# A change to a kernel

A Trainium2 kernel in raw Bass. Each change is traced through the code before it is run; then its result is given, and at the end why.

## The inputs

From the reference program:

~~~python
kernel_name = 'mk_rec_standalone_d1_rec_r8_666160'
_drawn_inputs = setup_inputs
def setup_inputs(seed: int=0):
    np.random.seed(seed)
    _w = jnp.asarray
    def _rec_inputs():
        import jax
        import jax.numpy as jnp
        _rk = jax.random.key(seed)
        r_x_ids = jax.random.randint(jax.random.fold_in(_rk, 1), (12500,), 0, 12500, jnp.int32)
        return r_x_ids
    r_x_ids = _rec_inputs()
    def _L0_rec_setup():
        import jax, jax.numpy as jnp
        import numpy as np
        N = 12500
        E = 400000
        D = 128
        NEG_SLOPE = 0.2
        def _spmm(row, col, vals, x):
            msg = vals[:, None] * x[col]
            return jax.ops.segment_sum(msg, row, num_segments=N)
        def _layer(x_prev, row, col, vals, W_a, b_a, W_b, b_b):
            h = _spmm(row, col, vals, x_prev)
            z = (h + x_prev) @ W_a.T + b_a + h * x_prev @ W_b.T + b_b
            return jnp.where(z >= 0, z, NEG_SLOPE * z)
        key = jax.random.key(seed)
        ks = jax.random.split(key, 16)
        x_ids = jnp.arange(N, dtype=jnp.int64) if jax.config.jax_enable_x64 else jnp.arange(N, dtype=jnp.int32)
        row = jax.random.randint(ks[0], (E,), 0, N)
        col = jax.random.randint(ks[1], (E,), 0, N)
        vals = jax.random.uniform(ks[2], (E,), dtype=jnp.float32)
        def xavier(k, shape):
            fan_in, fan_out = (shape[1], shape[0])
            limit = float(np.sqrt(6.0 / (fan_in + fan_out)))
            return jax.random.uniform(k, shape, jnp.float32, -limit, limit)
        emb = xavier(ks[3], (N, D))
        inp = {'x_ids': x_ids, 'row': row, 'col': col, 'vals': vals, 'emb': emb}
        names = ['W1_1', 'W1_2', 'W2_1', 'W2_2', 'W3_1', 'W3_2']
        for i, nm in enumerate(names):
            inp[nm] = xavier(ks[4 + i], (D, D))
            inp['b' + nm[1:]] = jnp.zeros((D,), jnp.float32)
        return inp
    _L0_rec_all = _L0_rec_setup()
    _L0_rec_in = {k: v for k, v in _L0_rec_all.items() if k in ('row', 'col', 'vals', 'emb', 'W1_1', 'b1_1', 'W1_2', 'b1_2', 'W2_1', 'b2_1', 'W2_2', 'b2_2', 'W3_1', 'b3_1', 'W3_2', 'b3_2')}
    del _L0_rec_all
    return {'r_x_ids': r_x_ids, 'L0_rec_row': _L0_rec_in['row'], 'L0_rec_col': _L0_rec_in['col'], 'L0_rec_vals': _L0_rec_in['vals'], 'L0_rec_emb': _L0_rec_in['emb'], 'L0_rec_W1_1': _L0_rec_in['W1_1'], 'L0_rec_b1_1': _L0_rec_in['b1_1'], 'L0_rec_W1_2': _L0_rec_in['W1_2'], 'L0_rec_b1_2': _L0_rec_in['b1_2'], 'L0_rec_W2_1': _L0_rec_in['W2_1'], 'L0_rec_b2_1': _L0_rec_in['b2_1'], 'L0_rec_W2_2': _L0_rec_in['W2_2'], 'L0_rec_b2_2': _L0_rec_in['b2_2'], 'L0_rec_W3_1': _L0_rec_in['W3_1'], 'L0_rec_b3_1': _L0_rec_in['b3_1'], 'L0_rec_W3_2': _L0_rec_in['W3_2'], 'L0_rec_b3_2': _L0_rec_in['b3_2']}
def setup_inputs(seed=0):
    import zlib
    import numpy as np
    out = dict(_drawn_inputs(seed))
    spreads = {'L0_rec_b1_1': (0.0, 0.1),
     'L0_rec_b1_2': (0.0, 0.1),
     'L0_rec_b2_1': (0.0, 0.1),
     'L0_rec_b2_2': (0.0, 0.1),
     'L0_rec_b3_1': (0.0, 2.0),
     'L0_rec_b3_2': (0.0, 2.0)}
    factors = {'L0_rec_W1_2': 64.0}
    for name, (base, spread) in spreads.items():
        noise = np.random.default_rng([zlib.crc32(name.encode()), seed]).standard_normal(out[name].shape)
        drawn = base * np.exp(spread * noise) if base else spread * noise
        out[name] = jnp.asarray(drawn.astype(out[name].dtype))
    for name, factor in factors.items():
        out[name] = (out[name] * factor).astype(out[name].dtype)
    return out
~~~

## The kernel

This version passes the check below. Parts that the changes do not touch are left out, as marked.

~~~python
from contextlib import ExitStack
import concourse.bass as bass
from concourse import mybir
F32 = mybir.dt.float32
BF16 = mybir.dt.bfloat16
I32 = mybir.dt.int32
ALU = mybir.AluOpType
ACT = mybir.ActivationFunctionType
AX = mybir.AxisListType
P = 128
N = 12500
E = 400000
D = 128
LAYERS = 3
SLOPE = 0.2
DMA = 16
BLK = 250
NB = N // BLK
HALF = BLK // 2
COLS = E // P
GRP = 5
RING = 4
STEP = GRP * RING
TILES = -(-(COLS + NB) // STEP) * STEP
# ... lines 25 to 36 stand in the diff
XOUT = XGROUPS // XR
ROUND = 12582912.0
def graph_layers(nc, ids, row, col, vals, emb, weights, biases, out):
    ctx = ExitStack()
    with ctx:
        def sb(name, shape, dt=F32):
# ... lines 43 to 105 stand in the diff
        LANE_BANKS = [(0, BANKL), (1, BANKL), (2, LANES - 2 * BANKL)]
        const_ready = sem("const_ready")
        edges_in = sem("edges_in")
        ids_in = sem("ids_in")
        w_in = sem("w_in")
        zero_filled = sem("zero_filled")
# ... lines 112 to 133 stand in the diff
        recs_in = sem("recs_in")
        x0_idx = sem("x0_idx")
        x0_got = [sem(f"x0_got{q}") for q in range(XR)]
        x0_turned = sem("x0_turned")
        x0_kept = sem("x0_kept")
        x0_stored = [sem(f"x0_stored{q}") for q in range(XR)]
# ... lines 140 to 146 left out
        prod_ready = sem("prod_ready")
        blk_zeroed = sem("blk_zeroed")
        zconst_ready = sem("zconst_ready")
        z_ready = sem("z_ready")
        low_ready = sem("low_ready")
        new_ready = sem("new_ready")
# ... lines 153 to 162 stand in the diff
            g = nc.gpsimd
# ... lines 164 to 177 stand in the diff
                   allow_small_or_imprecise_dtypes=True).then_inc(const_ready, 1)
            g.iota(iota_t[:, :], pattern=[[1, TAB // P]], base=0, channel_multiplier=TAB // P,
                   allow_small_or_imprecise_dtypes=True).then_inc(const_ready, 1)
            pool.sem_inc(hist_done, HISTCREDIT)
            pool.sem_inc(x0_kept, 1)
            pool.sem_inc(part_ready, READYCREDIT)
            pool.sem_inc(part_added, ADDCREDIT)
            def taken_up():
                pool.sem_inc(pool_groups, 1)
            with pool.Fori(0, XOUT) as j:
                for q in range(XR):
                    pool.wait_ge(x0_idx, j * XR + (q + 1))
                    taken_up()
                    for k in range(q * XG, q * XG + XG):
                        pool.indirect_dma_start(
                            out=xg[0:HALF, k, :], out_offset=None, in_=emb,
# ... lines 194 to 210 stand in the diff
                with pool.Fori(0, STEPS) as i:
                    for gr in range(RING):
                        pool.wait_ge(idx_ready, la * GROUPS + i * RING + (gr + 1))
                        taken_up()
                        for k in range(gr * GRP, gr * GRP + GRP):
                            pool.indirect_dma_start(
                                out=xg[:, k, :], out_offset=None, in_=x_now,
                                in_offset=bass.IndirectOffsetOnAxis(ap=idx[:, k:k + 1], axis=0),
                            ).then_inc(gathered[gr], DMA)
                pool.wait_ge(part_added, ADDCREDIT + la * TILES + TILES)
# ... lines 221 to 233 left out
        def _(sp):
# ... lines 235 to 238 left out
            for k, w in enumerate(weights):
                sp.dma_start(w_raw[:, k, :], w).then_inc(w_in, DMA)
            for k, b in enumerate(biases):
                sp.dma_start(bias[0:1, 1 + k % 2, k // 2, :], b.rearrange("(a d) -> a d", a=1)).then_inc(w_in, DMA)
            sp.wait_ge(zeros_ready, 1)
            fill = sorted_edges.rearrange("(p t) c -> p (t c)", p=P)
            for k in range(4):
                sp.dma_start(fill[:, k * ZW:(k + 1) * ZW], zeros[:, 0:ZW]).then_inc(zero_filled, DMA)
            x0_out = out.rearrange("(n k r) f -> n r k f", k=XG, r=HALF)
            x0_now = x_now.rearrange("(n k r) f -> n r k f", k=XG, r=HALF)
            with sp.Fori(0, XOUT) as j:
                for q in range(XR):
                    sp.wait_ge(x0_got[q], j * (XG * DMA) + XG * DMA)
                    sp.dma_start(x0_out[bass.ds(j * XR + q, 1), :, :, 0:D].rearrange("a r k f -> (a r) k f"),
# ... lines 253 to 265 stand in the diff
            with sp.Fori(0, LAYERS) as la:
                with sp.Fori(0, NB // 2) as j:
                    for q in range(2):
                        sp.wait_ge(new_ready, la * NB + j * 2 + (q + 1))
                        sp.dma_start(
                            new_out[bass.ds(j * 2 + q, 1), bass.ds(la + 1, 1), :, :, :].rearrange("a b r h d -> (a b r) h d"),
                            x_new[q]).then_inc(stored[q], DMA)
                        sp.dma_start(new_now[bass.ds(j * 2 + q, 1), :, :, :].rearrange("a r h d -> (a r) h d"),
                                     x_new[q]).then_inc(stored[q], DMA)
            for q in range(2):
                sp.wait_ge(stored[q], LAYERS * (NB // 2) * 2 * DMA)
        @block.scalar
        def _(act):
# ... lines 279 to 281 left out
            def x0_index(col0, q):
                s.activation(idx[0:HALF, q * XG:q * XG + XG], ids_t[:, col0], ACT.Copy).then_inc(x0_idx, 1)
            def x0_keep(n, count):
                act.wait_ge(x0_turned, count)
                s.activation(xT[:, bass.ds(n * (XG * HALF), XG * HALF)], ps[:, 3, 0:XG * HALF], ACT.Copy).then_inc(x0_kept, 1)
            for n in range(XR - 1):
                x0_index(slice(n * XG, n * XG + XG), n)
            x0_keep(0, 1)
            x0_index(slice((XR - 1) * XG, XR * XG), XR - 1)
            with act.Fori(0, XOUT - 1) as j:
                for q in range(XR):
                    x0_keep(j * XR + (q + 1), j * XR + (q + 2))
                    act.wait_ge(x0_stored[q], j * (2 * DMA) + 2 * DMA)
# ... lines 295 to 319 stand in the diff
                    for q in range(2):
                        act.wait_ge(z_ready, n + (q + 1))
                        if not first:
                            act.wait_ge(new_ready, n + (q - 1))
                        s.activation(low[q], zps[q], ACT.Copy, scale=SLOPE).then_inc(low_ready, 1)
                    if first:
                        act.wait_ge(zconst_ready, la + 1)
                    for q in range(2):
                        blk = bass.ds(j * (2 * BLK) + q * BLK, BLK)
                        s.activation(hT[:, blk], zero_blk, ACT.Copy).then_inc(blk_zeroed, 1)
# ... lines 330 to 337 left out
        def _(pe):
            t = nc.tensor
            pe.wait_ge(const_ready, CONSTS)
            pe.wait_ge(w_in, 4 * LAYERS * DMA)
            for k in range(2 * LAYERS):
                last = t.transpose(ps[:, 5 + k // 4, (k % 4) * D:(k % 4 + 1) * D], w_raw[:, k, :], ident[:, :])
            last.then_inc(w_turned, 1)
            pe.wait_ge(ids_float, 1)
            t.transpose(ps[0:HALF, 7, 0:N // HALF], ids_f[:, :], ident[0:N // HALF, 0:N // HALF]).then_inc(ids_turned, 1)
# ... lines 347 to 357 stand in the diff
            with pe.Fori(0, XOUT) as j:
                for q in range(XR):
                    for r in range(SR):
                        hist(j * (XR * SR) + (q * SR + r), r)
                    pe.wait_ge(x0_got[q], j * (XG * DMA) + XG * DMA)
                    pe.wait_ge(x0_kept, j * XR + (q + 1))
# ... lines 364 to 384 stand in the diff
                    for gr in range(RING):
                        n = la * GROUPS + i * RING
                        pe.wait_ge(gathered[gr], la * (STEPS * GRP * DMA) + i * (GRP * DMA) + GRP * DMA)
                        pe.wait_ge(sel_ready, n + (gr + 1))
                        pe.wait_ge(part_added, la * TILES + i * STEP + (gr + 1) * GRP)
                        for k in range(GRP):
                            last = t.matmul(part[(gr % 2) * GRP + k], xg[:, gr * GRP + k, :],
                                            sel[:, (gr % 2) * GRP + k, :], start=True, stop=True)
                        last.then_inc(part_ready, 1)
                def dense_pair(j, first):
                    n = la * NB + j * 2
                    for q in range(2):
# ... lines 397 to 400 left out
                        for h in range(2):
                            rows = slice(h * HALF, (h + 1) * HALF)
                            t.matmul(zps[q][:, h, :], sumT[q][:, rows], w_sb[:, bass.ds(la, 1), 0, :].rearrange("p a d -> p (a d)"), start=True, stop=False)
                            t.matmul(zps[q][:, h, :], prodT[q][:, rows], w_sb[:, bass.ds(la, 1), 1, :].rearrange("p a d -> p (a d)"), start=False, stop=False)
                            last = t.matmul(zps[q][:, h, :], ones_f[0:1, 0:HALF], bias[0:1, 0, bass.ds(la, 1), :].rearrange("p a d -> p (a d)"),
                                            start=False, stop=True)
                        last.then_inc(z_ready, 1)
                    for q in range(2):
# ... lines 409 to 411 left out
                        for h in range(2):
                            last = t.transpose(tps[q][:, h * HALF:(h + 1) * HALF], x_new[q][:, h, :], ident[0:HALF, 0:HALF])
# ... lines 414 to 418 left out
        def _(dve):
            v = nc.vector
            links = [0]
            def link(ins):
                links[0] += 1
                ins.then_inc(dve_link, 1)
                dve.wait_ge(dve_link, links[0])
            v.memset(zeros, 0.0).then_inc(zeros_ready, 1)
            dve.wait_ge(ids_in, DMA)
            v.tensor_copy(ids_f[:, :], ids_c[:, :]).then_inc(ids_float, 1)
# ... lines 429 to 437 stand in the diff
                                       block_of[:, bass.ds(it * LANES, LANES)][:, :, None].to_broadcast([P, LANES, NB]),
                                       iota_b[:, None, :].to_broadcast([P, LANES, NB]), ALU.is_equal)
            with dve.Fori(0, SOUT) as j:
                for r in range(SR):
                    dve.wait_ge(hist_done, j * SR + (r + 1))
                    one_hot(j * SR + r, r).then_inc(onehot_ready, 1)
            dve.wait_ge(w_turned, 1)
            wf = w_sb[:, :, :, :].rearrange("p l k d -> p (l k d)")
# ... lines 446 to 510 stand in the diff
                        _, offs = nc.values_load_multi_w_load_instructions(
                            table[0:1, bass.ds(t0 + gr * GRP, GRP)], engines=[mybir.EngineType.DVE],
                            min_val=0, max_val=N - BLK, skip_runtime_bounds_check_because="the table holds offsets of blocks")
                        dve.wait_ge(part_ready, la * GROUPS + i * RING + (READYCREDIT + gr + 1))
                        for k in range(GRP):
                            dve.wait_ge(part_added, la * TILES + i * STEP + (ADDCREDIT + gr * GRP + k))
                            blk = hT[:, bass.ds(offs[k], BLK)]
                            v.tensor_tensor(blk, blk, part[(gr % 2) * GRP + k], ALU.add).then_inc(part_added, 1)
                            if not (last_step and gr >= RING - 2):
                                built = select(t0, gr + 2, k)
# ... lines 521 to 564 left out
~~~

## The check

Each version is built for the chip and then run in the instruction-level simulator with its race detector on. The run must end, and the outputs must be finite and agree with the reference within bounds. A version can fail by a data race, a semaphore race, a deadlock, NaN or inf, wrong values, a read of memory that it has not written, or a refusal by the build. The simulator fills memory that was never written with NaN and refuses most reads of bytes that still belong to an earlier tile. The race detector takes semaphore waits and drains, with what follows from them, as order. Queue order serves between TensorE's matmuls and transposes, except in the row-tile case below; on another engine it does not order a compute instruction's write after an earlier compute instruction's read, whatever the distance. It also counts as data races, when nothing orders them, two engines on one PSUM bank and 32-partition quadrant, reads included; two matmuls from different row tiles of one tiling mode into one bank and quadrant; and two Pool instructions in which different Q7 cores both read or both write the same 16 partitions, the cores being counted from each operand's start partition. A wait on an engine's compute instruction covers its earlier compute instructions. Most reads of SBUF or PSUM bytes last written under another tensor's name are refused, padding included.

## Change 1, to the kernel above

~~~diff
--- before.py
+++ after.py
@@ -25,12 +25,22 @@
 STEPS = TILES // STEP
 GROUPS = TILES // GRP
 LANES = 25
-RANKS = COLS // LANES
+CHUNKS = COLS // LANES
 BANKL = 10
 SR = 5
-SOUT = RANKS // SR
+SOUT = CHUNKS // SR
+PAIRS = CHUNKS // 2
 OHW = LANES * NB
-TAB = -(-TILES // P) * P
+TABW = -(-TILES // P)
+TAB = TABW * P
+RUN = 8
+RUNS = 4
+SLOTS = RUN * RUNS
+assert LANES * P + NB * 2 * (RUN - 1) <= P * SLOTS
+DUMP = TAB * P // RUN
+PACK = 256.0
+QHI = 16.0
+OPW = LANES * P
 XG = 4
 XGROUPS = N // (HALF * XG)
 XR = RING * GRP // XG
@@ -43,63 +53,78 @@
             return ctx.enter_context(nc.sbuf_tensor(name, shape, dt))
         def sem(name):
             return ctx.enter_context(nc.semaphore(name))
-        sorted_edges = nc.dram_tensor("sorted_edges", [P * TILES, 3], F32, kind="Internal").ap()
+        sorted_edges = nc.dram_tensor("sorted_edges", [DUMP + RUNS * P, RUN * 2], F32, kind="Internal").ap()
+        chunk_places = nc.dram_tensor("chunk_places", [2, CHUNKS * NB], BF16, kind="Internal").ap()
         x_now = nc.dram_tensor("x_now", [N, D], F32, kind="Internal").ap()
         tile_offsets = nc.dram_tensor("tile_offsets", [P, TAB // P], I32, kind="Internal").ap()
         hT = sb("hT", [P, N])
         xT = sb("xT", [P, N])
-        recs = sb("recs", [P, TILES, 3])
+        recs = sb("recs", [P, 3, TAB])
         xg = sb("xg", [P, RING * GRP, D])
         sel = sb("sel", [P, 2 * GRP, BLK])
         oh_tab = sb("oh_tab", [P, TAB])
         ranked = sb("ranked", [P, OHW])
         idx = sb("idx", [P, RING * GRP], I32)
-        addr = sb("addr", [P, SR, LANES], I32)
+        run_idx = sb("run_idx", [P, 2, RUNS], I32)
+        run_tab = sb("run_tab", [P, RUNS, CHUNKS])
         place = sb("place", [P, 4, LANES])
-        stage = sb("stage", [P, SR, LANES, 3])
+        stage = sb("stage", [P, 2, SLOTS, 2])
+        first10 = sb("first10", [P, 2, NB], BF16)
         w_sb = sb("w_sb", [P, LAYERS, 2, D])
         bias = sb("bias", [1, 3, LAYERS, D])
         iota_w = sb("iota_w", [P, BLK])
         iota_b = sb("iota_b", [P, NB])
+        iota_p = sb("iota_p", [P, P])
+        iota_run = sb("iota_run", [P, RUNS * P])
         iota_t = sb("iota_t", [P, TAB // P])
         ident = sb("ident", [P, P])
-        ones_f = sb("ones_f", [1, P])
+        ones_f = sb("ones_f", [P, P])
+        before_f = sb("before_f", [P, P])
         ones_b = sb("ones_b", [P, P], BF16)
-        zero_b = sb("zero_b", [P, P], BF16)
+        to_row = sb("to_row", [P, 2 * CHUNKS - 1], BF16)
         before = sb("before", [P, P], BF16)
-        after = sb("after", [P, P], BF16)
         ids_c = sb("ids_c", [N // HALF, HALF], I32)
         ids_f = sb("ids_f", [N // HALF, HALF])
         ids_t = sb("ids_t", [HALF, N // HALF])
-        tot_b = sb("tot_b", [P, NB])
-        n_tiles = sb("n_tiles", [P, NB])
-        end_tile = sb("end_tile", [P, NB])
+        small = sb("small", [P, 14, NB + 1])
         tab_f = sb("tab_f", [P, TAB // P])
         tab_i = sb("tab_i", [P, TAB // P], I32)
+        places_hl = sb("places_hl", [CHUNKS, 2, NB], BF16)
         ps = ctx.enter_context(nc.psum_tensor("ps", [P, 8, 512], F32))
-        flat = recs[:, :, :].rearrange("p t c -> p (t c)")
+        flat = recs[:, :, :].rearrange("p c t -> p (c t)")
         raw_row = flat[:, 0:COLS].bitcast(I32)
         raw_col = flat[:, COLS:2 * COLS].bitcast(I32)
         raw_val = flat[:, 2 * COLS:3 * COLS]
-        rloc = flat[:, 0:COLS]
-        block_of = hT[:, 0:COLS]
-        w_raw = hT[:, 4000:4000 + 6 * D].rearrange("p (w d) -> p w d", d=D)
-        tot = hT[:, 5000:5000 + OHW].rearrange("p (b l) -> p b l", l=LANES)
-        scan_a = hT[:, 6500:6500 + OHW].rearrange("p (b l) -> p b l", l=LANES)
-        scan_b = hT[:, 8000:8000 + OHW].rearrange("p (b l) -> p b l", l=LANES)
-        base = hT[:, 9500:9500 + OHW].rearrange("p (b l) -> p b l", l=LANES)
-        base_l = hT[0:1, 11000:11000 + OHW]
+        packed = flat[:, 0:COLS]
+        hb = hT[:, :].bitcast(BF16)
+        block_of = hb[:, 0:COLS]
+        OP0 = (COLS + 1) // 2
+        to_part = [hT[:, OP0 + q * OPW:OP0 + (q + 1) * OPW].rearrange("p (l m) -> p l m", m=P) for q in range(2)]
+        QB0 = OP0 + 2 * OPW
+        places = hb[0:2, 2 * QB0:2 * QB0 + CHUNKS * NB]
+        W0 = QB0 + (CHUNKS * NB + 1) // 2
+        assert W0 + 6 * D <= N
+        w_raw = hT[:, W0:W0 + 6 * D].rearrange("p (w d) -> p w d", d=D)
+        counts = to_part[0].rearrange("p l m -> p (l m)")[0:CHUNKS, 0:OHW].rearrange("p (b l) -> p b l", l=LANES)
+        run_to = hT[0:CHUNKS, OP0 + OPW:OP0 + OPW + RUNS * P]
+        run_add = hT[0:CHUNKS, OP0 + OPW + RUNS * P:OP0 + OPW + 2 * RUNS * P]
+        unsorted = hT[:, 0:TABW * P * 2].rearrange("p (g l f) -> p g l f", l=P, f=2)
         zeros = sel[:, :, :].rearrange("p s w -> p (s w)")
-        ZW = TILES * 3 // 4
+        ZW = (DUMP + RUNS * P) * RUN * 2 // P // 4
         assert ZW <= 2 * GRP * BLK
-        oh = oh_tab[:, :].bitcast(BF16)[:, 0:SR * OHW].rearrange("p (r l b) -> p r l b", r=SR, b=NB)
+        ohb = oh_tab[:, :].bitcast(BF16)
+        oh = ohb[:, 0:SR * OHW].rearrange("p (r l b) -> p r l b", r=SR, b=NB)
+        SLOTW = LANES * SLOTS
+        in_slot = oh_tab[:, OHW:OHW + SLOTW].rearrange("p (l c) -> p l c", c=SLOTS)
+        moved = [m[:, 0:2 * SLOTW].rearrange("p (l f c) -> p l f c", f=2, c=SLOTS)
+                 for m in (zeros, xg[:, :, :].rearrange("p s d -> p (s d)"))]
         table = oh_tab[0:1, :].bitcast(I32)
         sumT = [sel[:, 0, :], sel[:, 1, :]]
         prodT = [sel[:, 2, :], sel[:, 3, :]]
         zero_blk = sel[:, 4, :]
         low = [xg[0:HALF, 0:2, :], xg[0:HALF, 2:4, :]]
         x_new = [xg[0:HALF, 4:6, :], xg[0:HALF, 6:8, :]]
-        acc = ps[:, 0:3, :]
+        acc = ps[0:CHUNKS, 0:3, :]
         part = [ps[:, 3 * g + k // 2, BLK * (k % 2):BLK * (k % 2 + 1)] for g in range(2) for k in range(GRP)]
         zps = [ps[0:HALF, q, 0:2 * D].rearrange("p (h d) -> p h d", h=2) for q in range(2)]
         tps = [ps[:, 2 + q, 0:BLK] for q in range(2)]
@@ -112,22 +137,35 @@
         zeros_ready = sem("zeros_ready")
         dve_link = sem("dve_link")
         rank_link = sem("rank_link")
-        counted = sem("counted")
+        sum_link = sem("sum_link")
+        slot_link = sem("slot_link")
         ids_float = sem("ids_float")
         ids_turned = sem("ids_turned")
         ids_ready = sem("ids_ready")
         w_turned = sem("w_turned")
         w_ready = sem("w_ready")
-        rloc_ready = sem("rloc_ready")
+        packed_ready = sem("packed_ready")
         onehot_ready = sem("onehot_ready")
         hist_done = sem("hist_done")
-        base_ready = sem("base_ready")
+        counts_ready = sem("counts_ready")
+        sums_ready = sem("sums_ready")
+        places_ready = sem("places_ready")
+        places_stored = sem("places_stored")
+        places_in = sem("places_in")
+        run_link = sem("run_link")
+        run_to_ready = sem("run_to_ready")
+        run_turned = sem("run_turned")
+        run_tab_ready = sem("run_tab_ready")
         onehot2_ready = sem("onehot2_ready")
         rank_ready = sem("rank_ready")
         rank_read = sem("rank_read")
-        addr_ready = sem("addr_ready")
+        moved_ready = sem("moved_ready")
+        ordered = sem("ordered")
         stage_ready = sem("stage_ready")
-        scattered = [sem(f"scattered{r}") for r in range(SR)]
+        scattered = [sem(f"scattered{q}") for q in range(2)]
+        turned = sem("turned")
+        turned_kept = [sem(f"turned_kept{f}") for f in range(2)]
+        col_ready = sem("col_ready")
         tab_ready = sem("tab_ready")
         tab_stored = sem("tab_stored")
         tab_in = sem("tab_in")
@@ -153,10 +191,18 @@
         new_turned = sem("new_turned")
         xT_ready = sem("xT_ready")
         stored = [sem(f"stored{q}") for q in range(2)]
-        CONSTS = 10
+        CONSTS = 13
         HISTCREDIT = SR
         READYCREDIT = RING
         ADDCREDIT = 2 * GRP
+        TURNS = [(f, g0, min(g0 + 4, TABW)) for g0 in range(0, TABW, 4) for f in range(2)]
+        def keep_turned(eng, copy, field, *how):
+            rows = recs[:, 2 * field, :].rearrange("p (t g) -> p g t", g=TABW)
+            for m, (f, g0, g1) in enumerate(TURNS):
+                if f == field:
+                    eng.wait_ge(turned, m + 1)
+                    copy(rows[:, g0:g1, :], ps[:, m % 8, 0:(g1 - g0) * P].rearrange("p (g t) -> p g t", t=P),
+                         *how).then_inc(turned_kept[f], 1)
         block = ctx.enter_context(nc.Block())
         @block.gpsimd
         def _(pool):
@@ -164,14 +210,19 @@
             g.memset(ident[:, :], 0.0).then_inc(const_ready, 1)
             g.memset(ones_f[:, :], 1.0).then_inc(const_ready, 1)
             g.memset(ones_b[:, :], 1.0).then_inc(const_ready, 1)
-            g.memset(zero_b[:, :], 0.0).then_inc(const_ready, 1)
+            g.memset(to_row[:, :], 0.0).then_inc(const_ready, 1)
             pool.wait_ge(const_ready, 4)
+            g.memset(to_row[:, CHUNKS - 1:CHUNKS], 1.0).then_inc(const_ready, 1)
+            g.affine_select(out=before_f[:, :], in_=ones_f[:, :], compare_op=ALU.is_gt, fill=0.0,
+                            base=0, pattern=[[1, P]], channel_multiplier=-1).then_inc(const_ready, 1)
             g.affine_select(out=ident[:, :], in_=ident[:, :], compare_op=ALU.not_equal, fill=1.0,
                             base=0, pattern=[[-1, P]], channel_multiplier=1).then_inc(const_ready, 1)
             g.affine_select(out=before[:, :], in_=ones_b[:, :], compare_op=ALU.is_gt, fill=0.0,
                             base=0, pattern=[[1, P]], channel_multiplier=-1).then_inc(const_ready, 1)
-            g.affine_select(out=after[:, :], in_=ones_b[:, :], compare_op=ALU.is_ge, fill=0.0,
-                            base=0, pattern=[[-1, P]], channel_multiplier=1).then_inc(const_ready, 1)
+            g.iota(iota_p[:, :], pattern=[[1, P]], base=0, channel_multiplier=0,
+                   allow_small_or_imprecise_dtypes=True).then_inc(const_ready, 1)
+            g.iota(iota_run[:, :], pattern=[[1, RUNS * P]], base=0, channel_multiplier=0,
+                   allow_small_or_imprecise_dtypes=True).then_inc(const_ready, 1)
             g.iota(iota_b[:, :], pattern=[[1, NB]], base=0, channel_multiplier=0,
                    allow_small_or_imprecise_dtypes=True).then_inc(const_ready, 1)
             g.iota(iota_w[:, :], pattern=[[1, BLK]], base=0, channel_multiplier=0,
@@ -194,17 +245,24 @@
                             in_offset=bass.IndirectOffsetOnAxis(ap=idx[0:HALF, k:k + 1], axis=0),
                         ).then_inc(x0_got[q], DMA)
             pool.wait_ge(zero_filled, 4 * DMA)
-            with pool.Fori(0, SOUT) as j:
-                for r in range(SR):
-                    pool.wait_ge(addr_ready, j * SR + (r + 1))
-                    pool.wait_ge(stage_ready, j * SR + (r + 1))
-                    taken_up()
-                    for k in range(LANES):
-                        pool.indirect_dma_start(
-                            out=sorted_edges,
-                            out_offset=bass.IndirectOffsetOnAxis(ap=addr[:, r, k:k + 1], axis=0),
-                            in_=stage[:, r, k, :], in_offset=None,
-                        ).then_inc(scattered[r], DMA)
+            def scatter(i, q, first):
+                pool.wait_ge(stage_ready, i * 2 + (q + 1))
+                if not (first and q == 0):
+                    pool.wait_ge(scattered[1 - q], i * (RUNS * DMA) + q * (RUNS * DMA))
+                taken_up()
+                for k in range(RUNS):
+                    pool.indirect_dma_start(
+                        out=sorted_edges,
+                        out_offset=bass.IndirectOffsetOnAxis(ap=run_idx[:, q, k:k + 1], axis=0),
+                        in_=stage[:, q, k * RUN:(k + 1) * RUN, :].rearrange("p c f -> p (c f)"), in_offset=None,
+                        compute_op=ALU.add,
+                    ).then_inc(scattered[q], DMA)
+            for q in range(2):
+                scatter(0, q, True)
+            with pool.Fori(1, PAIRS) as i:
+                for q in range(2):
+                    scatter(i, q, False)
+            scatter(PAIRS, 0, False)
             for q in range(XR):
                 pool.wait_ge(x0_stored[q], XOUT * 2 * DMA)
             with pool.Fori(0, LAYERS) as la:
@@ -253,13 +311,18 @@
                                  xg[0:HALF, q * XG:q * XG + XG, :]).then_inc(x0_stored[q], DMA)
                     sp.dma_start(x0_now[bass.ds(j * XR + q, 1), :, :, :].rearrange("a r k f -> (a r) k f"),
                                  xg[0:HALF, q * XG:q * XG + XG, :]).then_inc(x0_stored[q], DMA)
+            sp.wait_ge(places_ready, 1)
+            for k in range(2):
+                sp.dma_start(chunk_places[k, :].rearrange("(c b) -> c b", b=NB), places_hl[:, k, :]).then_inc(places_stored, DMA)
+            sp.wait_ge(places_stored, 2 * DMA)
+            sp.dma_start(places, chunk_places).then_inc(places_in, DMA)
             sp.wait_ge(tab_ready, 1)
             sp.dma_start(tile_offsets, tab_i[:, :]).then_inc(tab_stored, DMA)
             sp.wait_ge(tab_stored, DMA)
-            for r in range(SR):
-                sp.wait_ge(scattered[r], SOUT * LANES * DMA)
-            sp.dma_start(recs[:, :, :], sorted_edges.rearrange("(p t) c -> p t c", p=P)).then_inc(recs_in, DMA)
-            sp.wait_ge(counted, RANKS)
+            sp.wait_ge(scattered[0], (PAIRS + 1) * RUNS * DMA)
+            sp.wait_ge(scattered[1], PAIRS * RUNS * DMA)
+            sp.dma_start(unsorted.rearrange("p g l f -> p (g l f)"),
+                         sorted_edges[0:DUMP, :].rearrange("(p t) c -> p (t c)", p=P)).then_inc(recs_in, DMA)
             sp.dma_start(table, tile_offsets.rearrange("p t -> (p t)").rearrange("(a t) -> a t", a=1)).then_inc(tab_in, DMA)
             new_out = out.rearrange("(n h r) (l d) -> n l r h d", h=2, r=HALF, d=D)
             new_now = x_now.rearrange("(n h r) d -> n r h d", h=2, r=HALF)
@@ -295,25 +358,27 @@
                     x0_index(bass.ds(j * (XR * XG) + (XR + q) * XG, XG), q)
             for n in range(XGROUPS - XR + 1, XGROUPS):
                 x0_keep(n, n + 1)
-            act.wait_ge(edges_in, 3 * DMA)
-            act.wait_ge(rloc_ready, 1)
-            def stage_records(it, r):
-                c = bass.ds(it * LANES, LANES)
-                s.activation(stage[:, r, :, 0], raw_col[:, c], ACT.Copy)
-                s.activation(stage[:, r, :, 1], rloc[:, c], ACT.Copy)
-                s.activation(stage[:, r, :, 2], raw_val[:, c], ACT.Copy).then_inc(stage_ready, 1)
-            for r in range(SR):
-                stage_records(r, r)
-            with act.Fori(1, SOUT) as j:
-                for r in range(SR):
-                    act.wait_ge(scattered[r], j * (LANES * DMA))
-                    stage_records(j * SR + r, r)
-            act.wait_ge(recs_in, DMA)
+            act.wait_ge(run_tab_ready, 1)
+            def stage_chunk(i, q, first):
+                if not first:
+                    act.wait_ge(scattered[q], i * (RUNS * DMA))
+                s.activation(run_idx[:, q, :], run_tab[:, :, bass.ds(i * 2 + q, 1)].rearrange("p k a -> p (k a)"), ACT.Copy)
+                act.wait_ge(ordered, i * 2 + (q + 1))
+                s.activation(stage[:, q, :, :], ps[:, 6 + q, 0:2 * SLOTS].rearrange("p (f c) -> p c f", f=2),
+                             ACT.Copy).then_inc(stage_ready, 1)
+            for q in range(2):
+                stage_chunk(0, q, True)
+            with act.Fori(1, PAIRS) as i:
+                for q in range(2):
+                    stage_chunk(i, q, False)
+            stage_chunk(PAIRS, 0, False)
+            keep_turned(act, s.activation, 1, ACT.Copy)
+            act.wait_ge(col_ready, 1)
             with act.Fori(0, LAYERS) as la:
                 with act.Fori(0, STEPS) as i:
                     for gr in range(RING):
                         act.wait_ge(part_ready, la * GROUPS + i * RING + (gr + 1))
-                        s.activation(idx[:, gr * GRP:gr * GRP + GRP], recs[:, bass.ds(i * STEP + gr * GRP, GRP), 0],
+                        s.activation(idx[:, gr * GRP:gr * GRP + GRP], recs[:, 0, bass.ds(i * STEP + gr * GRP, GRP)],
                                      ACT.Copy).then_inc(idx_ready, 1)
                 def dense_pair(j, first):
                     n = la * NB + j * 2
@@ -347,11 +412,11 @@
             pe.wait_ge(zeros_ready, 1)
             zb = zeros.bitcast(BF16)
             for a, lanes in LANE_BANKS:
-                t.matmul(acc[:, a, 0:lanes * NB], zero_b[:, :], zb[:, 0:lanes * NB], start=True, stop=True)
+                t.matmul(acc[:, a, 0:lanes * NB], to_row[:, 0:CHUNKS], zb[:, 0:lanes * NB], start=True, stop=True)
             def hist(it, r):
                 pe.wait_ge(onehot_ready, it + 1)
                 for a, lanes in LANE_BANKS:
-                    last = t.matmul(acc[:, a, 0:lanes * NB], ones_b[:, :],
+                    last = t.matmul(acc[:, a, 0:lanes * NB], to_row[:, bass.ds(it * -1 + (CHUNKS - 1), CHUNKS)],
                                     oh[:, r, a * BANKL:a * BANKL + lanes, :].rearrange("p l b -> p (l b)"),
                                     start=False, stop=True, skip_group_check=True)
                 last.then_inc(hist_done, 1)
@@ -364,21 +429,61 @@
                     for k in range(XG):
                         last = t.transpose(ps[:, 3, k * HALF:(k + 1) * HALF], xg[0:HALF, q * XG + k, :], ident[0:HALF, 0:HALF])
                     last.then_inc(x0_turned, 1)
-            pe.wait_ge(base_ready, 1)
-            for a, lanes in LANE_BANKS:
-                t.matmul(acc[:, a, 0:lanes * NB], ones_f[0:1, :],
-                         base_l[:, a * BANKL * NB:(a * BANKL + lanes) * NB], start=True, stop=True)
-            with pe.Fori(0, SOUT) as j:
-                for r in range(SR):
-                    pe.wait_ge(onehot2_ready, j * SR + (r + 1))
-                    for stage_, lhs in enumerate((before, after)):
-                        if stage_:
-                            pe.wait_ge(rank_read, j * SR + (r + 1))
-                        for a, lanes in LANE_BANKS:
-                            last = t.matmul(acc[:, a, 0:lanes * NB], lhs[:, :],
-                                            oh[:, r, a * BANKL:a * BANKL + lanes, :].rearrange("p l b -> p (l b)"),
-                                            start=False, stop=True, skip_group_check=True)
-                        last.then_inc(counted if stage_ else rank_ready, 1)
+            pe.wait_ge(counts_ready, 1)
+            t.matmul(ps[:, 4, 0:NB], ones_f[0:CHUNKS, :], small[0:CHUNKS, 0, 0:NB], start=True, stop=True)
+            t.matmul(ps[0:CHUNKS, 5, 0:NB], before_f[0:CHUNKS, 0:CHUNKS], small[0:CHUNKS, 0, 0:NB],
+                     start=True, stop=True).then_inc(sums_ready, 1)
+            pe.wait_ge(run_to_ready, 1)
+            for k in range(RUNS):
+                last = t.transpose(ps[:, 7, k * CHUNKS:(k + 1) * CHUNKS],
+                                   run_to.rearrange("c (p k) -> c k p", k=RUNS)[:, k, :], ident[0:CHUNKS, 0:CHUNKS])
+            last.then_inc(run_turned, 1)
+            pe.wait_ge(places_in, DMA)
+            def rank(i, q, first):
+                n = i * 2 + q
+                pe.wait_ge(onehot2_ready, n + 1)
+                if not first:
+                    pe.wait_ge(rank_read, n - 1)
+                mm = lambda a, l0, l1, lhs, rhs, **kw: t.matmul(
+                    ps[:, 3 * q + a, (l0 - a * BANKL) * NB:(l1 - a * BANKL) * NB], lhs, rhs, skip_group_check=True, **kw)
+                spread = lambda src, k: src[:, None, :].to_broadcast([src.shape[0], k, NB])
+                for a, lanes in LANE_BANKS:
+                    l0, l1 = a * BANKL, a * BANKL + lanes
+                    mm(a, l0, l1, ones_b[0:2, :], spread(places[:, bass.ds(n * NB, NB)], lanes), start=True, stop=False)
+                    mm(a, l0, l1, before[:, :], oh[:, q, l0:l1, :].rearrange("p l b -> p (l b)"), start=False, stop=False)
+                    if a:
+                        mm(a, l0, l1, ones_b[:, :], spread(first10[:, q, :], lanes), start=False, stop=False)
+                    for src in range(BANKL if a else 0, l1 - 1):
+                        to = max(l0, src + 1)
+                        last = mm(a, to, l1, ones_b[:, :], spread(oh[:, q, src, :], l1 - to), start=False, stop=src == l1 - 2)
+                last.then_inc(rank_ready, 1)
+            def order(i, q, first):
+                n = i * 2 + q
+                pe.wait_ge(moved_ready, n + 1)
+                if not first:
+                    pe.wait_ge(stage_ready, n - 1)
+                for k in range(LANES):
+                    last = t.matmul(ps[:, 6 + q, 0:2 * SLOTS], to_part[q][:, k, :],
+                                    moved[q][:, k, :, :].rearrange("p f c -> p (f c)"), start=k == 0, stop=k == LANES - 1)
+                last.then_inc(ordered, 1)
+            rank(0, 0, True)
+            rank(0, 1, True)
+            order(0, 0, True)
+            rank(1, 0, False)
+            order(0, 1, True)
+            with pe.Fori(1, PAIRS) as i:
+                rank(i, 1, False)
+                order(i, 0, False)
+                rank(i + 1, 0, False)
+                order(i, 1, False)
+            order(PAIRS, 0, False)
+            pe.wait_ge(recs_in, DMA)
+            for m, (f, g0, g1) in enumerate(TURNS):
+                if m >= 8:
+                    pe.wait_ge(turned_kept[f], (m - 8) // 2 + 1)
+                for k in range(g0, g1):
+                    last = t.transpose(ps[:, m % 8, (k - g0) * P:(k - g0 + 1) * P], unsorted[:, k, :, f], ident[:, :])
+                last.then_inc(turned, 1)
             pe.wait_ge(w_ready, 1)
             with pe.Fori(0, LAYERS) as la:
                 with pe.Fori(0, STEPS) as i:
@@ -429,9 +534,11 @@
             dve.wait_ge(ids_turned, 1)
             v.tensor_copy(ids_t[:, :], ps[0:HALF, 7, 0:N // HALF]).then_inc(ids_ready, 1)
             dve.wait_ge(edges_in, 3 * DMA)
-            link(v.tensor_scalar(block_of, raw_row, -(BLK - 1) / 2, 1.0 / BLK, ALU.add, ALU.mult))
-            link(v.tensor_scalar(block_of, block_of, ROUND, -ROUND, ALU.add, ALU.add))
-            v.scalar_tensor_tensor(rloc, block_of, -float(BLK), raw_row, ALU.mult, ALU.add).then_inc(rloc_ready, 1)
+            exact = hT[:, OP0:OP0 + COLS]
+            link(v.tensor_scalar(exact, raw_row, -(BLK - 1) / 2, 1.0 / BLK, ALU.add, ALU.mult))
+            link(v.tensor_scalar(block_of, exact, ROUND, -ROUND, ALU.add, ALU.add))
+            link(v.scalar_tensor_tensor(packed, block_of, -float(BLK), raw_row, ALU.mult, ALU.add))
+            v.scalar_tensor_tensor(packed, raw_col, PACK, packed, ALU.mult, ALU.add).then_inc(packed_ready, 1)
             dve.wait_ge(const_ready, CONSTS)
             def one_hot(it, r):
                 return v.tensor_tensor(oh[:, r, :, :],
@@ -446,65 +553,121 @@
             v.tensor_copy(wf[:, 0:4 * D], ps[:, 5, 0:4 * D])
             v.tensor_copy(wf[:, 4 * D:6 * D], ps[:, 6, 0:2 * D])
             v.tensor_tensor(bias[0:1, 0, :, :], bias[0:1, 1, :, :], bias[0:1, 2, :, :], ALU.add).then_inc(w_ready, 1)
-            dve.wait_ge(hist_done, RANKS + SR)
-            v.tensor_copy(tot[:, :, 0:2 * BANKL].rearrange("p b (a l) -> p a l b", a=2),
+            names = "count sum_ before_ n_tiles end_tile ones cursor run0 phase n_runs end_run start_run at shift".split()
+            of = {name: small[0:CHUNKS, k, 0:NB] for k, name in enumerate(names)}
+            whole = {name: small[:, k, 0:NB] for k, name in enumerate(names)}
+            dve.wait_ge(hist_done, CHUNKS + SR)
+            v.tensor_copy(counts[:, :, 0:2 * BANKL].rearrange("p b (a l) -> p a l b", a=2),
                           acc[:, 0:2, 0:BANKL * NB].rearrange("p a (l b) -> p a l b", b=NB))
-            link(v.tensor_copy(tot[:, :, 2 * BANKL:LANES].rearrange("p b l -> p l b"),
+            link(v.tensor_copy(counts[:, :, 2 * BANKL:LANES].rearrange("p b l -> p l b"),
                                acc[:, 2, 0:(LANES - 2 * BANKL) * NB].rearrange("p (l b) -> p l b", b=NB)))
-            link(v.tensor_reduce(tot_b[:, :], tot, AX.X, ALU.add))
-            link(v.tensor_scalar(n_tiles[:, :], tot_b[:, :], (P - 1) / 2, 1.0 / P, ALU.add, ALU.mult))
-            link(v.tensor_scalar(n_tiles[:, :], n_tiles[:, :], ROUND, -ROUND, ALU.add, ALU.add))
-            link(v.memset(tot_b[:, :], 1.0))
-            link(v.tensor_tensor_scan(end_tile[:, :], tot_b[:, :], n_tiles[:, :], 0.0, ALU.mult, ALU.add))
-            link(v.memset(scan_a, 1.0))
-            v.memset(scan_a[:, :, 0:1], 0.0)
-            v.tensor_copy(scan_b[:, :, 1:LANES], tot[:, :, 0:LANES - 1])
-            link(v.tensor_tensor(tot_b[:, :], end_tile[:, :], n_tiles[:, :], ALU.subtract))
-            link(v.tensor_scalar(scan_b[:, :, 0], tot_b[:, :], float(P), None, ALU.mult))
-            link(v.tensor_tensor_scan(base.rearrange("p b l -> p (b l)"), scan_a.rearrange("p b l -> p (b l)"),
-                                      scan_b.rearrange("p b l -> p (b l)"), 0.0, ALU.mult, ALU.add))
-            v.tensor_copy(base_l.rearrange("p (l b) -> p b l", b=NB), base[0:1, :, :]).then_inc(base_ready, 1)
+            v.memset(whole["ones"], 1.0)
+            v.tensor_reduce(of["count"], counts, AX.X, ALU.add).then_inc(counts_ready, 1)
+            dve.wait_ge(sums_ready, 1)
+            link(v.tensor_scalar(whole["sum_"], ps[:, 4, 0:NB], (P - 1) / 2, 1.0 / P, ALU.add, ALU.mult))
+            link(v.tensor_scalar(whole["n_tiles"], whole["sum_"], ROUND, -ROUND, ALU.add, ALU.add))
+            link(v.tensor_tensor_scan(whole["end_tile"], whole["ones"], whole["n_tiles"], 0.0, ALU.mult, ALU.add))
+            link(v.tensor_tensor(whole["at"], whole["end_tile"], whole["n_tiles"], ALU.subtract))
+            link(v.scalar_tensor_tensor(of["cursor"], of["at"], float(P), ps[0:CHUNKS, 5, 0:NB], ALU.mult, ALU.add))
+            link(v.tensor_scalar(of["before_"], of["cursor"], -(RUN - 1) / 2, 1.0 / RUN, ALU.add, ALU.mult))
+            link(v.tensor_scalar(of["run0"], of["before_"], ROUND, -ROUND, ALU.add, ALU.add))
+            link(v.scalar_tensor_tensor(of["phase"], of["run0"], -float(RUN), of["cursor"], ALU.mult, ALU.add))
+            link(v.tensor_tensor(of["at"], of["phase"], of["count"], ALU.add))
+            link(v.tensor_scalar(of["before_"], of["at"], (RUN - 1) / 2, 1.0 / RUN, ALU.add, ALU.mult))
+            link(v.tensor_scalar(of["n_runs"], of["before_"], ROUND, -ROUND, ALU.add, ALU.add))
+            link(v.tensor_tensor_scan(of["end_run"], of["ones"], of["n_runs"], 0.0, ALU.mult, ALU.add))
+            link(v.tensor_tensor(of["start_run"], of["end_run"], of["n_runs"], ALU.subtract))
+            link(v.scalar_tensor_tensor(of["at"], of["start_run"], float(RUN), of["phase"], ALU.mult, ALU.add))
+            link(v.tensor_scalar(of["before_"], of["at"], -(QHI - 1) / 2, 1.0 / QHI, ALU.add, ALU.mult))
+            link(v.tensor_scalar(of["cursor"], of["before_"], ROUND, -ROUND, ALU.add, ALU.add))
+            v.tensor_scalar(places_hl[:, 0, :], of["cursor"], QHI, None, ALU.mult)
+            v.scalar_tensor_tensor(places_hl[:, 1, :], of["cursor"], -QHI, of["at"],
+                                   ALU.mult, ALU.add).then_inc(places_ready, 1)
+            link(v.tensor_tensor(of["shift"], of["run0"], of["start_run"], ALU.subtract))
+            step_at = small[0:CHUNKS, names.index("start_run"), :]
+            step_by = small[0:CHUNKS, names.index("sum_"), :]
+            v.tensor_copy(step_at[:, NB:NB + 1], of["end_run"][:, NB - 1:NB])
+            v.tensor_copy(step_by[:, 0:1], of["shift"][:, 0:1])
+            v.tensor_tensor(step_by[:, 1:NB], of["shift"][:, 1:NB], of["shift"][:, 0:NB - 1], ALU.subtract)
+            v.tensor_scalar(step_by[:, NB:NB + 1], of["shift"][:, NB - 1:NB], -1.0, float(DUMP), ALU.mult, ALU.add)
+            link(v.tensor_copy(run_to, iota_run[0:CHUNKS, :]))
+            with dve.Fori(0, NB + 1) as b:
+                v.tensor_scalar(run_add, iota_run[0:CHUNKS, :], step_at[:, bass.ds(b, 1)], step_by[:, bass.ds(b, 1)],
+                                ALU.is_ge, ALU.mult).then_inc(run_link, 1)
+                dve.wait_ge(run_link, b * 2 + 1)
+                v.tensor_tensor(run_to, run_to, run_add, ALU.add).then_inc(run_link, 1)
+                dve.wait_ge(run_link, b * 2 + 2)
+            v.engine_nop().then_inc(run_to_ready, 1)
             big = ranked[:, :].rearrange("p (t b) -> p t b", b=NB)
-            link(v.tensor_tensor(big, iota_t[:, :, None].to_broadcast([P, TAB // P, NB]),
-                                 end_tile[:, None, :].to_broadcast([P, TAB // P, NB]), ALU.is_ge))
+            link(v.tensor_tensor(big, iota_t[:, :, None].to_broadcast([P, TABW, NB]),
+                                 whole["end_tile"][:, None, :].to_broadcast([P, TABW, NB]), ALU.is_ge))
             link(v.tensor_reduce(tab_f[:, :], big, AX.X, ALU.add))
             v.tensor_scalar(tab_i[:, :], tab_f[:, :], float(NB - 1), float(BLK), ALU.min, ALU.mult).then_inc(tab_ready, 1)
-            step_links = [0]
-            def rank_step(it, r, j, first):
+            dve.wait_ge(run_turned, 1)
+            v.tensor_copy(run_tab[:, :, :].rearrange("p k c -> p (k c)"), ps[:, 7, 0:RUNS * CHUNKS]).then_inc(run_tab_ready, 1)
+            def one_hot_sum(n, q):
+                one_hot(n, q).then_inc(sum_link, 1)
+                dve.wait_ge(sum_link, n + 1)
+                with nc.allow_low_precision(reason="counts up to ten are exact"):
+                    v.tensor_reduce(first10[:, q, :], oh[:, q, 0:BANKL, :].rearrange("p l b -> p b l"),
+                                    AX.X, ALU.add).then_inc(onehot2_ready, 1)
+            def chunk(i, q, first, more):
+                n = i * 2 + q
+                links_of = [0]
                 def chain(ins):
-                    step_links[0] += 1
+                    links_of[0] += 1
                     ins.then_inc(rank_link, 1)
-                    dve.wait_ge(rank_link, it * 4 + step_links[0])
-                step_links[0] = 0
-                dve.wait_ge(rank_ready, it + 1)
-                v.tensor_tensor(ranked[:, 0:2 * BANKL * NB].rearrange("p (a x) -> p a x", a=2), acc[:, 0:2, 0:BANKL * NB],
-                                oh[:, r, 0:2 * BANKL, :].rearrange("p (a l) b -> p a (l b)", a=2), ALU.mult)
-                v.tensor_tensor(ranked[:, 2 * BANKL * NB:OHW], acc[:, 2, 0:(LANES - 2 * BANKL) * NB],
-                                oh[:, r, 2 * BANKL:LANES, :].rearrange("p l b -> p (l b)"), ALU.mult).then_inc(rank_read, 1)
-                dve.wait_ge(rank_read, it + 1)
+                    dve.wait_ge(rank_link, n * 4 + links_of[0])
+                if more:
+                    one_hot_sum(n + 1, 1 - q)
+                dve.wait_ge(rank_ready, n + 1)
+                v.tensor_tensor(ranked[:, 0:2 * BANKL * NB].rearrange("p (a x) -> p a x", a=2),
+                                ps[:, 3 * q:3 * q + 2, 0:BANKL * NB],
+                                oh[:, q, 0:2 * BANKL, :].rearrange("p (a l) b -> p a (l b)", a=2), ALU.mult)
+                v.tensor_tensor(ranked[:, 2 * BANKL * NB:OHW], ps[:, 3 * q + 2, 0:(LANES - 2 * BANKL) * NB],
+                                oh[:, q, 2 * BANKL:LANES, :].rearrange("p l b -> p (l b)"), ALU.mult).then_inc(rank_read, 1)
+                dve.wait_ge(rank_read, n + 1)
                 chain(v.tensor_reduce(place[:, 0, :], ranked[:, :].rearrange("p (l b) -> p l b", b=NB), AX.X, ALU.add))
-                chain(v.tensor_scalar(place[:, 1, :], place[:, 0, :], -(P - 1) / 2, 1.0 / P, ALU.add, ALU.mult))
+                chain(v.tensor_scalar(place[:, 1, :], place[:, 0, :], -(SLOTS - 1) / 2, 1.0 / SLOTS, ALU.add, ALU.mult))
                 chain(v.tensor_scalar(place[:, 2, :], place[:, 1, :], ROUND, -ROUND, ALU.add, ALU.add))
-                chain(v.scalar_tensor_tensor(place[:, 3, :], place[:, 2, :], -float(P), place[:, 0, :], ALU.mult, ALU.add))
+                v.scalar_tensor_tensor(place[:, 3, :], place[:, 2, :], -float(SLOTS), place[:, 0, :],
+                                       ALU.mult, ALU.add).then_inc(slot_link, 1)
                 if not first:
-                    dve.wait_ge(scattered[r], j * (LANES * DMA))
-                v.scalar_tensor_tensor(addr[:, r, :], place[:, 3, :], float(TILES), place[:, 2, :],
-                                       ALU.mult, ALU.add).then_inc(addr_ready, 1)
-            def rank_round(j, first):
-                for r in range(SR):
-                    one_hot(j * SR + r, r).then_inc(onehot2_ready, 1)
-                    rank_step(j * SR + r, r, j, first)
-            rank_round(0, True)
-            with dve.Fori(1, SOUT) as j:
-                rank_round(j, False)
+                    dve.wait_ge(ordered, n - 1)
+                v.tensor_tensor(to_part[q], place[:, 2, :][:, :, None].to_broadcast([P, LANES, P]),
+                                iota_p[:, None, :].to_broadcast([P, LANES, P]), ALU.is_equal)
+                dve.wait_ge(slot_link, n + 1)
+                chain(v.tensor_tensor(in_slot, place[:, 3, :][:, :, None].to_broadcast([P, LANES, SLOTS]),
+                                      iota_p[:, None, 0:SLOTS].to_broadcast([P, LANES, SLOTS]), ALU.is_equal))
+                for f, field in enumerate((packed, raw_val)):
+                    last = v.tensor_tensor(moved[q][:, :, f, :], in_slot,
+                                           field[:, bass.ds(n * LANES, LANES)][:, :, None].to_broadcast([P, LANES, SLOTS]),
+                                           ALU.mult)
+                last.then_inc(moved_ready, 1)
+            one_hot_sum(0, 0)
+            for q in range(2):
+                chunk(0, q, True, True)
+            with dve.Fori(1, PAIRS) as i:
+                for q in range(2):
+                    chunk(i, q, False, True)
+            chunk(PAIRS, 0, False, False)
+            keep_turned(dve, v.tensor_copy, 0)
+            dve.wait_ge(turned_kept[0], len(TURNS) // 2)
+            link(v.tensor_scalar(recs[:, 1, :], recs[:, 0, :], -(PACK - 1) / 2, 1.0 / PACK, ALU.add, ALU.mult))
+            link(v.tensor_scalar(recs[:, 1, :], recs[:, 1, :], ROUND, -ROUND, ALU.add, ALU.add))
+            row_in = hT[:, 0:TAB]
+            link(v.scalar_tensor_tensor(row_in, recs[:, 1, :], -PACK, recs[:, 0, :], ALU.mult, ALU.add))
+            v.tensor_copy(recs[:, 0, :], recs[:, 1, :]).then_inc(col_ready, 1)
+            dve.wait_ge(col_ready, 1)
+            link(v.tensor_copy(recs[:, 1, :], row_in))
+            dve.wait_ge(turned_kept[1], len(TURNS) // 2)
             link(v.memset(hT[:, :], 0.0))
-            dve.wait_ge(recs_in, DMA)
             dve.wait_ge(tab_in, DMA)
             with dve.Fori(0, LAYERS) as la:
                 def select(t0, gr, k):
                     slot = (gr % 2) * GRP + k
                     at = bass.ds(t0 + (gr * GRP + k), 1)
-                    return v.tensor_scalar(sel[:, slot, :], iota_w[:, :], recs[:, at, 1], recs[:, at, 2],
+                    return v.tensor_scalar(sel[:, slot, :], iota_w[:, :], recs[:, 1, at], recs[:, 2, at],
                                            ALU.is_equal, ALU.mult)
                 def step(t0, i, last_step):
                     for gr in range(RING):
~~~

### Trace

1. The diff, in order.
- Constants: CHUNKS=125, PAIRS=62, TABW=25, TAB=3200, SLOTS=32, DUMP=51200.
- Buffers: `sorted_edges` becomes [51712,16]; `chunk_places`, `run_idx`, `run_tab`, `first10`, `to_row` and `small` are new; views are recut in `hT`, `oh_tab`, `zeros` and `xg`; `acc` keeps banks 0-2 on 125 partitions.
- Semaphores: `addr_ready`, `counted`, `base_ready`, `rloc_ready` go; `ordered`, `moved_ready`, `places_in`, `run_turned`, `turned` and others arrive; CONSTS=13.
- Pool: constants; the scatter becomes four accumulating DMAs per chunk.
- SP: places round trip; `unsorted` is loaded.
- Act: `run_idx`, `stage` from banks 6/7, then `keep_turned`.
- PE: histogram into row `it`; sums in banks 4/5; run transposes in bank 7; `rank` in banks 3q..3q+2; `order` in 6+q; final transposes.
- DVE: packed fields, prefix sums, run map, chunk loop, unpacking.

2. Views. OP0=1563, QB0=1563+6400=7963, W0=7963+3125=11088, and 11088+768=11856 ≤ 12500. ZW=51712·16/128/4=1616 ≤ 2500. `in_slot` occupies words 1250..2049 of `oh_tab`; `oh` for q=0,1 is 2500 bf16, words 0..1249. They are disjoint.

3. Constants. Four memsets, then to_row, before_f, ident, before, iota_p, iota_run, iota_b, iota_w, iota_t: 4+9=13, equal to `CONSTS = 13`. `pool.wait_ge(const_ready, 4)` precedes the second write of `to_row` and the reads of `ident` and `ones`.

4. Histogram. At it=0 the window is `to_row[:, 124:249]`, whose first column is the one at 124, so row 0 gets the counts; at it=124 the window starts at 0 and its last column is the one. The other rows add zero. Bits come from the three start=True matmuls. This is right.

5. Does the accumulating scatter name a row twice within one DMA? Used runs map to `run0 + offset` per block; blocks start at multiples of 128, so they share no 8-slot row. Unused runs have step `-shift + DUMP`, giving row j+51200 ≤ 51711: unique and in bounds. Successive chunks: q=0 waits `scattered[1] ≥ i*64`, q=1 waits `scattered[0] ≥ i*64+64`, each the full count of the previous chunk. Accumulates on common rows are therefore serial, as the Trainium skill's DMA page demands for any accumulating DMA beside another access.

6. Chunk handshakes. `rank` n waits `rank_read ≥ n-1`, so chunk n-2 has been read out of the same banks. `order` n waits `stage_ready ≥ n-1`, the same distance. Issue order is rank 0, rank 1, order 0, rank 2, order 1, and so on. DVE chunk 0 makes one-hot 1 before waiting for rank 0, and chunk 1 makes one-hot 2 into q=0 after `rank_read`, whose read followed rank 0. Chunk 124 is `rank(62,0)` on the last trip and `order(62,0)` at the end. No cycle appears.

7. PSUM banks at the first use of each. `rank(0,0)` writes 0-2: DVE read `acc` for `counts` earlier, and `onehot2_ready` follows that. Banks 4 and 5 for `rank(0,1)`: DVE reads the sums before `onehot2_ready` reaches 2. Bank 7: DVE copies `run_tab` before `moved_ready`.

8. Bank 3 is next. `rank(0,1)` has q=1, a=0, and writes `ps[:, 3 * q + a, ...]`, that is bank 3, on all partitions. Who used it before? PE's `t.transpose(ps[:, 3, k * HALF:...])`, read by Act in `x0_keep`: `s.activation(xT..., ps[:, 3, 0:XG * HALF], ACT.Copy).then_inc(x0_kept, 1)`. With XOUT=5 and XR=5 there are 25 groups. Pool gives one credit, so after the last copy `x0_kept` is 26.

9. Does PE wait for 26? Its loop waits `x0_kept ≥ j*XR + (q+1)`, at most 4·5+5=25, which covers the copy of group 23, not of group 24. PE then waits only `counts_ready`, `run_to_ready`, `places_in`, `onehot2_ready` (1, then 2).

10. Could those carry Act's last copy indirectly? `counts_ready`, `run_to_ready` and `onehot2_ready` come from DVE, whose waits up to there are on inputs, constants, PE (`ids_turned`, `hist_done`, `w_turned`, `sums_ready`, `run_turned`) and itself; `rank_ready` for chunk 0 is PE again. `places_in` comes from an SP DMA; SP waited `zeros_ready`, `x0_got`, `places_ready`, `places_stored`, none from Act's last copy. Act's first increment after it is `stage_ready`, which needs `ordered`, and `order(0,0)` is issued after `rank(0,1)`. Act's hidden lines stand before its copies, so they cannot close this. Before the change the ranking used only banks 0-2.

11. So Act's read of group 24 and PE's write of bank 3 have no order: the same bank and quadrants on two engines. The Trainium skill's PSUM page calls that a collision and requires a semaphore between them. It would rarely overlap in time, but the missing order stands on every schedule.

12. A similar question for SBUF: `moved[1]` lies in `xg` words 0..1599 (slots 0..12) and `moved[0]` in `zeros`. The last `x0_stored` DMAs read `xg`; only Pool waits `XOUT*2*DMA`, after all scatters. The fill reads `zeros`; only Pool waits `zero_filled`, and DVE's `moved` precedes any dependence on Pool's scatter. DVE is linked to SP only by `places_in`, a later DMA of that queue, and the Trainium skill's DMA page says completion is not FIFO per issuing engine. Two further unordered write-after-read pairs follow.

13. Final transposes: eight banks, and m≥8 waits for the matching field's copy (m−8)//2+1, correct for both fields since TURNS alternates. `hT` is zeroed after `turned_kept` of both fields. These are sound.

14. Weighing: arithmetic, indices and handshakes hold. The bank 3 reuse by `rank(0,1)` without the last `x0_kept` is independent of DMA queue behaviour and certain; the `xg` and `zeros` overwrites support the same class. The forecast is a data race.

Verdict before the run: it fails with a data race (chance of passing: 7 in 100).

### Result

The version failed with a data race.

~~~text
PsumBankConflict: PSUM bank conflict (core 0): PE WRITE(ps) and the earlier Activation READ(ps) both use PSUM bank 3, partitions 0-31, and nothing orders them: the earlier instruction is Activation instruction #50 and engine PE is only synchronized with Activation instructions through #49.
Prior Instruction I-701 : ACT Activation wait:S[x0_turned]>=25 out=[dt.float32@xT_set+12000:[[12500, 128], [1, 500]]] in=[dt.float32@ps_set+1536:[[4096, 128], [1, 500]], 0, 1, 0] func=ActivationFunctionType.Copy  update:S[x0_kept]++1
Current Instruction I-1355 :  PE Matmult wait:S[onehot2_ready]>=2 out=[dt.float32@ps_set+1536:[[4096, 128], [1, 500]]] in=[dt.bfloat16@hT_set+15976:[[25000, 2], [0, 10], [1, 50]], dt.bfloat16@ones_b_set:[[128, 2], [1, 128]]] start_tensor_calc=True stop_tensor_calc=False tile_size=(32, 128) tile_position=(0, 0) 
~~~

## Trying a fix

Steps 8 to 11 found this: Activation #50, `x0_turned` at 25, reads bank 3; PE, ordered through #49, overwrites it in `rank(0, 1, True)`. PE needs `x0_kept` at 26. Step 12's `zeros` and `xg` overwrites need `zero_filled` and `x0_stored` waits on DVE.

~~~diff
--- before.py
+++ after.py
@@ -468,4 +468,5 @@
                 last.then_inc(ordered, 1)
             rank(0, 0, True)
+            pe.wait_ge(x0_kept, XGROUPS + 1)
             rank(0, 1, True)
             order(0, 0, True)
@@ -645,4 +646,7 @@
                                            ALU.mult)
                 last.then_inc(moved_ready, 1)
+            dve.wait_ge(zero_filled, 4 * DMA)
+            for q in range(XR):
+                dve.wait_ge(x0_stored[q], XOUT * 2 * DMA)
             one_hot_sum(0, 0)
             for q in range(2):
~~~

Twenty-five copies plus Pool's credit bring `x0_kept` to 26, so PE's wait includes the last read of bank 3. DVE's waits take the full 64 of the fill and 160 of each store ring before `moved` is written. None of these producers needs the ranking, so no cycle should arise. The remaining risk is a later fault in the sorting or unpacking that this first message hid; the handshakes there appear sound, so a pass is likely. Chance of passing: 82 in 100.

The patched version passed the check.

The run confirms the patch; it was not run on a chip. It cures the fault and keeps the change. No run tried the PE wait without the DVE waits, so they are not proven needed. They stand earlier than necessary, before the first one-hots, and `x0_stored[4]` guards slots 16 to 19, which `moved[1]` leaves alone. The `x0_kept` wait could stand on DVE before `one_hot_sum(0, 0)`, reaching PE through `onehot2_ready`.

## Why change 1 failed

The check counts two engines on one PSUM bank and quadrant as a data race where nothing orders them, reads included.

Before the change, PE's next writes to bank 3 were matmuls into `part`. They wait for `gathered`, hence for Pool's gathers and Act's `idx_ready`, which follows Act's last copy.

On a chip an overlap would raise `PSUM_COLLISION` and spoil data; whether a read finished so long before the write would ever overlap it is not run.

The trace in hindsight. Steps 8 to 11 decided it, with the right pair and the right count, 25 against 26.

Step 12, "DVE is linked to SP only by `places_in`", is false: SP also issues `w_in`, PE waits for it, and DVE waits for `w_turned`. Those loads are issued before the fill, so they cover neither DMA set, and the doubt stands.

Step 10, "Act's hidden lines stand before its copies", is false: one left-out run does, another follows the `blk_zeroed` copies, too late to matter.

Step 12's further pairs are ordered in the patched version by the DVE waits on `zero_filled` and `x0_stored`. Before it, the full counts of `places_stored` and `places_in` ordered the earlier reads only in the rings that those DMAs share with them: in one ring a later packet's write comes after an earlier packet's read, while nothing is ordered across engines, over which a DMA's packets may be spread. Step 12's "Two further unordered write-after-read pairs follow" goes too far in drawing this from completion order alone, and no message named the pairs, so they are possible, not shown.

To carry over. When a change moves an accumulator into a PSUM bank that an earlier phase used, count whether the writer's waits reach that phase's last evacuation; a loop wait for the previous copy, with a starting credit, leaves the final one uncovered.
